# Vector-engine schedule rework: staggered batch statistics, drip-fed rstd chains, a two-group lag for the second layer norm, and bias loads moved to the Pool queue

A Trainium2 kernel in raw Bass, reviewed for correctness before it was run.

## The reference

~~~python
import numpy as np
import jax
import jax.numpy as jnp
def _softmax(x, axis=-1):
    return jax.nn.softmax(x, axis=axis)
def _gelu(x):
    return jax.nn.gelu(x, approximate=True)
def _silu(x):
    return jax.nn.silu(x)
def _sigmoid(x):
    return jax.nn.sigmoid(x)
def _layernorm(x, axis=-1, eps=1e-05):
    m = jnp.mean(x, axis=axis, keepdims=True)
    v = jnp.var(x, axis=axis, keepdims=True)
    return (x - m) / jnp.sqrt(v + eps)
def _scatter_add(tgt, idx, src, axis=0):
    return tgt.at[idx].add(src)
def _segment_sum(src, seg, n):
    return jax.ops.segment_sum(src, seg, n)
kernel_name = 'mk_seq_preln_d1_jaxref_r8_1e9da8'
def setup_inputs(seed: int=0):
    np.random.seed(seed)
    _w = jnp.asarray
    def _L0_attn_setup():
        import jax, jax.numpy as jnp
        import numpy as np
        B, S, D, H = (2, 256, 128, 16)
        DEPTH = D // H
        EPS = 1e-06
        def _split_heads(t):
            b, s, _ = t.shape
            return t.reshape(b, s, H, DEPTH).transpose(0, 2, 1, 3)
        key = jax.random.key(seed)
        ks = jax.random.split(key, 6)
        glorot = lambda k: jax.random.uniform(k, (D, D), jnp.float32, -1.0, 1.0) * np.sqrt(6.0 / (D + D))
        return {'x': jax.random.normal(ks[0], (B, S, D), jnp.float32), 'Wq': glorot(ks[1]), 'bq': jnp.zeros((D,), jnp.float32), 'Wk': glorot(ks[2]), 'bk': jnp.zeros((D,), jnp.float32), 'Wv': glorot(ks[3]), 'bv': jnp.zeros((D,), jnp.float32), 'Wo': glorot(ks[4]), 'bo': jnp.zeros((D,), jnp.float32), 'gamma': jnp.ones((D,), jnp.float32), 'beta': jnp.zeros((D,), jnp.float32)}
    _L0_attn_in = _L0_attn_setup()
    def _L0_ffn_setup():
        import jax, jax.numpy as jnp
        import numpy as np
        CAPACITY_RATIO = 0.75
        key = jax.random.key(seed)
        k1, k2, k3 = jax.random.split(key, 3)
        B, L, D = (4, 1024, 128)
        x = jax.random.normal(k1, (B, L, D), dtype=jnp.float32)
        w_router = jax.random.normal(k2, (D,), dtype=jnp.float32) * 0.02
        w_block = jax.random.normal(k3, (D, D), dtype=jnp.float32) * 0.02
        return {'x': x, 'w_router': w_router, 'w_block': w_block}
    _L0_ffn_in = _L0_ffn_setup()
    _d = {'L0_attn_x': _L0_attn_in['x'], 'L0_attn_Wq': _L0_attn_in['Wq'], 'L0_attn_bq': _L0_attn_in['bq'], 'L0_attn_Wk': _L0_attn_in['Wk'], 'L0_attn_bk': _L0_attn_in['bk'], 'L0_attn_Wv': _L0_attn_in['Wv'], 'L0_attn_bv': _L0_attn_in['bv'], 'L0_attn_Wo': _L0_attn_in['Wo'], 'L0_attn_bo': _L0_attn_in['bo'], 'L0_attn_gamma': _L0_attn_in['gamma'], 'L0_attn_beta': _L0_attn_in['beta'], 'L0_ffn_w_router': _L0_ffn_in['w_router'], 'L0_ffn_w_block': _L0_ffn_in['w_block']}
    _x0 = _d['L0_attn_x']
    _d['L0_attn_x'] = jax.random.normal(jax.random.fold_in(jax.random.key(seed), 1), (4, 1024, 128), dtype=_x0.dtype)
    del _x0
    return _d
def reference(L0_attn_x, L0_attn_Wq, L0_attn_bq, L0_attn_Wk, L0_attn_bk, L0_attn_Wv, L0_attn_bv, L0_attn_Wo, L0_attn_bo, L0_attn_gamma, L0_attn_beta, L0_ffn_w_router, L0_ffn_w_block):
    def _L0_attn_ref(x, Wq, bq, Wk, bk, Wv, bv, Wo, bo, gamma, beta):
        import jax, jax.numpy as jnp
        import numpy as np
        B, S, D, H = (2, 256, 128, 16)
        DEPTH = D // H
        EPS = 1e-06
        def _split_heads(t):
            b, s, _ = t.shape
            return t.reshape(b, s, H, DEPTH).transpose(0, 2, 1, 3)
        b, s, d = x.shape
        q = _split_heads(x @ Wq + bq)
        k = _split_heads(x @ Wk + bk)
        v = _split_heads(x @ Wv + bv)
        q = jax.nn.elu(q) + 1.0
        k = jax.nn.elu(k) + 1.0
        k = k / jnp.sqrt(jnp.sum(k * k, axis=-1, keepdims=True) + EPS)
        scores = jnp.einsum('bhqd,bhkd->bhqk', q, k)
        attn = jnp.einsum('bhqk,bhkd->bhqd', scores, v)
        attn = attn.transpose(0, 2, 1, 3).reshape(b, s, d)
        out = attn @ Wo + bo
        y = x + out
        mu = jnp.mean(y, axis=-1, keepdims=True)
        var = jnp.mean(jnp.square(y - mu), axis=-1, keepdims=True)
        return (y - mu) / jnp.sqrt(var + EPS) * gamma + beta
    def _L0_ffn_ref(x, w_router, w_block):
        import jax, jax.numpy as jnp
        import numpy as np
        CAPACITY_RATIO = 0.75
        B, L, D = x.shape
        k = max(1, int(L * CAPACITY_RATIO))
        scores = jnp.einsum('bld,d->bl', x, w_router)
        _, top_idx = jax.lax.top_k(scores, k)
        selected = jnp.take_along_axis(x, top_idx[:, :, None], axis=1)
        processed = jax.nn.gelu(jnp.einsum('bkd,de->bke', selected, w_block))
        batch_idx = jnp.arange(B)[:, None]
        out = x.at[batch_idx, top_idx].set(processed)
        return out
    x = L0_attn_x
    x = x + _L0_attn_ref(_layernorm(x, axis=-1), L0_attn_Wq, L0_attn_bq, L0_attn_Wk, L0_attn_bk, L0_attn_Wv, L0_attn_bv, L0_attn_Wo, L0_attn_bo, L0_attn_gamma, L0_attn_beta)
    x = x + _L0_ffn_ref(_layernorm(x, axis=-1), L0_ffn_w_router, L0_ffn_w_block)
    return x
_drawn_inputs = setup_inputs
def setup_inputs(seed=0):
    import zlib
    import numpy as np
    out = dict(_drawn_inputs(seed))
    spreads = {'L0_attn_bq': (0.0, 0.1),
     'L0_attn_bk': (0.0, 0.1),
     'L0_attn_bv': (0.0, 0.1),
     'L0_attn_bo': (0.0, 0.1),
     'L0_attn_gamma': (1.0, 0.2),
     'L0_attn_beta': (0.0, 0.1)}
    factors = {}
    for name, (base, spread) in spreads.items():
        noise = np.random.default_rng([zlib.crc32(name.encode()), seed]).standard_normal(out[name].shape)
        drawn = base * np.exp(spread * noise) if base else spread * noise
        out[name] = jnp.asarray(drawn.astype(out[name].dtype))
    for name, factor in factors.items():
        out[name] = (out[name] * factor).astype(out[name].dtype)
    return out
~~~

## The kernel before

This version passed the check below.

~~~python
from contextlib import ExitStack
import concourse.bass as bass
from concourse import mybir
ALU = mybir.AluOpType
ACT = mybir.ActivationFunctionType
F32 = mybir.dt.float32
BF16 = mybir.dt.bfloat16
I32 = mybir.dt.int32
PLAN = dict(XL=1, FILL=12, CR=12, Y=(3, 3, 3, 3, 3, 2, 3, 2),
    pe=[("th","u",0),("q","u",1),("kv","u",1),("vk","b",5),("M","b",5),("y","u",7),("sr","u",10),("th2","u",9),("rank","r",1),("z","u",9)],
    act=[("chT","u",0),("eq","u",1),("n1","b",-1),("ek","u",1),("seed","b",4),("cM","b",5),("sq","u",2),("cv","u",1),("csr","u",10),("ch2","u",9),("crank","r",1),("yn","u",7),("n3","u",8),("gelu","u",9)],
    dve=[("qh","u",1),("mvk","b",5),("kh","u",1),("n1","b",-2),("kn","b",4),("rs","s",7),("cmp","p",0),("sc","u",9),("merge","r",1)],
    pool=[("ks","u",2),("res","u",7),("xb","u",2),("final","r",2),("ties","r",0)])
P = 128
HEADS, DEPTH = 16, 8
LN_EPS = 1e-5
ATTN_EPS = 1e-6
CAPACITY = 0.75
TH = 4
def preln_linear_attention_mod_ffn(nc, x, wq, bq, wk, bk, wv, bv, wo, bo, gamma, beta, w_router, w_block, out):
    B, L, D = x.shape
    assert D == P and HEADS * DEPTH == D and L % (2 * TH * P) == 0
    T = L // P
    U = B * T // TH
    HW = TH * P
    KEEP = max(1, int(L * CAPACITY))
    assert T == 2 * TH
    KRING = 6
    XL = PLAN["XL"]
    Y_BANKS = PLAN["Y"]
    PIECES = 2 * T
    FILL = PLAN["FILL"]
    CR = PLAN["CR"]
    compare_at, compared_in, left = {}, {}, 0
    i = 0
    last_rs = max(lag for st, k, lag in PLAN["dve"] if st == "rs") + U + XL
    while left < B * PIECES:
        ready = min(B, max(0, (i - CR) // 2 + 1)) * PIECES
        n = min(ready - left, FILL if i < last_rs else PIECES)
        compare_at[i] = list(range(left, left + n))
        left += n
        for b in range(B):
            if left >= (b + 1) * PIECES and b not in compared_in:
                compared_in[b] = i
        i += 1
    ROUNDS = i + 6
    def plan(engine):
        for i in range(ROUNDS):
            for stage, kind, lag in PLAN[engine]:
                if kind == "u" and 0 <= i - lag < U:
                    yield i, stage, i - lag
                if kind == "s" and 0 <= i - lag < U + XL:
                    yield i, stage, i - lag
                if kind == "b" and (i - lag) % 2 == 0 and 0 <= (i - lag) // 2 < B:
                    yield i, stage, (i - lag) // 2
                if kind == "r":
                    for b in range(B):
                        if compared_in[b] + lag == i:
                            yield i, stage, b
                if kind == "p":
                    yield i, stage, i
    x_v = x.rearrange("b (t p) d -> b p t d", p=P)
    out_v = out.rearrange("b (t p) d -> b p t d", p=P)
    with ExitStack() as ctx:
        def sb(name, shape, dt=F32):
            return ctx.enter_context(nc.sbuf_tensor(name, shape, dt))
        def sem(name):
            return ctx.enter_context(nc.semaphore(name))
        x_sb = sb("x_sb", [P, B * T, D])
        norm_sb = sb("norm_sb", [P, B * T, D])
        hT = sb("hT", [P, U, HW])
        qT = sb("qT", [P, U, HW])
        exp_q = sb("exp_q", [P, 2, HW])
        exp_k = sb("exp_k", [P, 2, HW])
        k_sb = sb("k_sb", [P, KRING, TH, D])
        k2_sb = sb("k2_sb", [P, 2, TH * HEADS, DEPTH])
        k_add4 = sb("k_add4", [P, 2, TH * HEADS, 4])
        k_add2 = sb("k_add2", [P, 2, TH * HEADS, 2])
        k_ssq = sb("k_ssq", [P, 2, T * HEADS])
        k_seed = sb("k_seed", [P, 2, T * HEADS])
        k_tmp = sb("k_tmp", [P, T * HEADS])
        k_rnorm = sb("k_rnorm", [P, T * HEADS])
        v_sb = sb("v_sb", [P, KRING, TH, D])
        vk_sb = sb("vk_sb", [P, 2, P])
        M_sb = sb("M_sb", [P, B, P])
        yn_sb = sb("yn_sb", [P, 2, TH, D])
        h2T = sb("h2T", [P, 2, HW])
        g_sb = sb("g_sb", [P, B * T, D])
        s_col = sb("s_col", [P, B * T])
        s_row = sb("s_row", [P, B, T * P])
        beats = sb("beats", [P, 2, T, T * P], BF16)
        ties = sb("ties", [P, 2, T, P], BF16)
        rank_sb = sb("rank_sb", [P, 2, T])
        dropped = sb("dropped", [P, 2, T], I32)
        bn1 = sb("bn1", [P, B, T // 2, 6])
        bn2 = sb("bn2", [P, U + XL, T // 2, 6])
        r1 = sb("r1", [P, B, T])
        var1, root1, root1b = sb("var1", [P, B, T]), sb("root1", [P, B, T]), sb("root1b", [P, B, T])
        bits1 = sb("bits1", [P, B, T], I32)
        shift1 = sb("shift1", [P, B, T])
        r2 = sb("r2", [P, U + XL, T])
        shift2 = sb("shift2", [P, U + XL, T])
        var = sb("var", [P, T])
        root = sb("root", [P, T])
        root2 = sb("root2", [P, T])
        bits = sb("bits", [P, T], I32)
        eps1 = sb("eps1", [P, B, T])
        eps2 = sb("eps2", [P, T])
        ident = sb("ident", [P, P])
        lower = sb("lower", [P, P])
        head_mask = sb("head_mask", [P, P])
        minus1 = sb("minus1", [P, 1])
        ones_col = sb("ones_col", [P, 1], BF16)
        ones3 = sb("ones3", [3, HW], BF16)
        wq_sb = sb("wq_sb", [P, P])
        wkv_sb = sb("wkv_sb", [P, 2 * P])
        wo_sb = sb("wo_sb", [P, P])
        wz_sb = sb("wz_sb", [P, P + 1])
        gamma_sb = sb("gamma_sb", [P, P])
        beta_sb = sb("beta_sb", [P, P])
        bias_f = sb("bias_f", [3, 4 * P])
        bias_cut = sb("bias_cut", [3, 4 * P], BF16)
        minus_later = sb("minus_later", [3, 2])
        bias3 = sb("bias3", [3, 4 * P], BF16)
        bank = ctx.enter_context(nc.psum_tensor("bank", [P, 8, HW], F32))
        Q_BANK = 2
        def kv_ps(u):
            return bank[:, 4:6, :].rearrange("p a (t c) -> p (a t) c", c=2 * P)
        def z_ps():
            return bank[:, 6:8, 0:2 * (P + 1)].rearrange("p a (t c) -> p a t c", c=P + 1)
        x_in = [sem(f"x_in{b}") for b in range(2 * B)]
        wq_in, wkv_in, wo_in, wz_in = sem("wq_in"), sem("wkv_in"), sem("wo_in"), sem("wz_in")
        bias_in, gb_in = sem("bias_in"), sem("gb_in")
        out_stored = sem("out_stored")
        pool_chain = sem("pool_chain")
        dve_chain = sem("dve_chain")
        ident_set, lower_set, mask_set = sem("ident_set"), sem("lower_set"), sem("mask_set")
        dve_const, bias_set = sem("dve_const"), sem("bias_set")
        r1_done, h_done, h_done_act = sem("r1_done"), sem("h_done"), sem("h_done_act")
        t_fulls, t_frees = (sem("t0_full"), sem("t1_full")), (sem("t0_free"), sem("t1_free"))
        vk_full, vk_done = sem("vk_full"), sem("vk_done")
        hT_done, q_full, expq_done, q_done = sem("hT_done"), sem("q_full"), sem("expq_done"), sem("q_done")
        kv_full, expk_done, k_done, k2_done = sem("kv_full"), sem("expk_done"), sem("k_done"), sem("k2_done")
        rnorm_done, kn_done, v_done = sem("rnorm_done"), sem("kn_done"), sem("v_done")
        xb_done = sem("xb_done")
        ssq_done, seed_done, ln_done = sem("ssq_done"), sem("seed_done"), sem("ln_done")
        rstd_step, later_set = sem("rstd_step"), sem("later_set")
        y_full, r2_done, yn_done = sem("y_full"), sem("r2_done"), sem("yn_done")
        x1_done, h2_done = sem("x1_done"), sem("h2_done")
        h2T_done, z_full, gelu_done, s_col_done = sem("h2T_done"), sem("z_full"), sem("gelu_done"), sem("s_col_done")
        beats_done, equal_done, ties_done = sem("beats_done"), sem("equal_done"), sem("ties_done")
        dropped_done, merged, final_done = sem("dropped_done"), sem("merged"), sem("final_done")
        t_at, n_at = {}, [0, 0]
        BANK_OF = {"h": 0, "h2": 0, "M": 1, "s": 1, "r": 1}
        for i, stage, n in plan("pe"):
            use = {"th": "h", "th2": "h2", "vk": "M", "sr": "s", "rank": "r"}.get(stage)
            if use:
                t_at[use, n] = n_at[BANK_OF[use]]
                n_at[BANK_OF[use]] += 1
        copies = [[], []]
        for i, stage, n in plan("act"):
            use = {"chT": "h", "ch2": "h2", "cM": "M", "csr": "s", "crank": "r"}.get(stage)
            if use:
                copies[BANK_OF[use]].append(t_at[use, n])
        assert copies == [list(range(n_at[0])), list(range(n_at[1]))], "order"
        def t_bank(use):
            return bank[:, BANK_OF[use[0]], :]
        def stats(bn, group):
            v = bn[:, group].rearrange("p g (e s) -> p (g e) s", s=3)
            return v[:, :, 1], v[:, :, 2]
        def pairs(ap, g):
            return ap[:, 2 * g:2 * g + 2, :].rearrange("p t d -> p d t")
        block = ctx.enter_context(nc.Block())
        @block.sync
        def _(sp):
            for u in range(U):
                b, a = u // 2, TH * (u % 2)
                if u != 1:
                    sp.dma_start(x_sb[:, TH * u:TH * u + TH, :], x_v[b, :, a:a + TH, :]).then_inc(x_in[u], 16)
                if u == 0:
                    sp.dma_start(wq_sb[:], wq).then_inc(wq_in, 16)
                    sp.dma_start(wkv_sb[:, 0:P], wk).then_inc(wkv_in, 16)
                    sp.dma_start(wkv_sb[:, P:2 * P], wv).then_inc(wkv_in, 16)
            for u in range(U):
                sp.wait_ge(final_done, u + 1)
                b, a = u // 2, TH * (u % 2)
                sp.dma_start(out_v[b, :, a:a + TH, :], g_sb[:, TH * u:TH * u + TH, :]).then_inc(out_stored, 16)
            sp.wait_ge(out_stored, 16 * U)
        @block.gpsimd
        def _(pool):
            chain = [0]
            def link(ins):
                chain[0] += 1
                ins.then_inc(pool_chain, 1)
                pool.wait_ge(pool_chain, chain[0])
            link(nc.gpsimd.memset(ident[:], 0.0))
            nc.gpsimd.affine_select(out=ident[:], in_=ident[:], compare_op=ALU.not_equal, fill=1.0, base=0,
                                    pattern=[[-1, P]], channel_multiplier=1).then_inc(ident_set, 1)
            def masks():
                link(nc.gpsimd.memset(minus_later[:], -1.0))
                nc.gpsimd.affine_select(out=minus_later[:], in_=minus_later[:], compare_op=ALU.is_ge, fill=0.0, base=-1,
                                        pattern=[[-1, 2]], channel_multiplier=1).then_inc(later_set, 1)
                link(nc.gpsimd.memset(lower[:], 1.0))
                nc.gpsimd.affine_select(out=lower[:], in_=lower[:], compare_op=ALU.is_gt, fill=0.0, base=0,
                                        pattern=[[1, P]], channel_multiplier=-1).then_inc(lower_set, 1)
                link(nc.gpsimd.memset(head_mask[:], 1.0))
                link(nc.gpsimd.affine_select(out=head_mask[:], in_=head_mask[:], compare_op=ALU.is_ge, fill=0.0, base=0,
                                             pattern=[[-DEPTH, HEADS], [0, DEPTH]], channel_multiplier=1))
                nc.gpsimd.affine_select(out=head_mask[:], in_=head_mask[:], compare_op=ALU.is_ge, fill=0.0,
                                        base=DEPTH - 1, pattern=[[DEPTH, HEADS], [0, DEPTH]],
                                        channel_multiplier=-1).then_inc(mask_set, 1)
            def key_sums(u):
                s, b = u % 2, u // 2
                pool.wait_ge(k2_done, u + 1)
                k2 = k2_sb[:, s]
                o = k_ssq[:, b % 2, s * TH * HEADS:(s + 1) * TH * HEADS]
                link(nc.gpsimd.tensor_tensor(k_add4[:, s], k2[:, :, 0:4], k2[:, :, 4:8], ALU.add))
                link(nc.gpsimd.tensor_tensor(k_add2[:, s], k_add4[:, s, :, 0:2], k_add4[:, s, :, 2:4], ALU.add))
                if u % 2 == 0 and b >= 2:
                    pool.wait_ge(rnorm_done, b - 1)
                link(nc.gpsimd.tensor_tensor(o, k_add2[:, s, :, 0], k_add2[:, s, :, 1], ALU.add))
                nc.gpsimd.tensor_scalar(o, o, 1.0, ATTN_EPS, ALU.mult, ALU.add).then_inc(ssq_done, 1)
            def add_beta(u):
                pool.wait_ge(h_done_act if u % 2 else h_done, u // 2 + 1)
                if u == 0:
                    pool.wait_ge(gb_in, 32)
                a = TH * u
                nc.gpsimd.tensor_tensor(x_sb[:, a:a + TH], x_sb[:, a:a + TH],
                                        beta_sb[:].unsqueeze(1).to_broadcast([P, TH, D]), ALU.add).then_inc(xb_done, 1)
            def residual(u):
                a = TH * u
                pool.wait_ge(yn_done, u + 1)
                link(nc.gpsimd.tensor_tensor(yn_sb[:, u % 2], yn_sb[:, u % 2],
                                             gamma_sb[:].unsqueeze(1).to_broadcast([P, TH, D]), ALU.mult))
                pool.wait_ge(xb_done, u + 1)
                nc.gpsimd.tensor_tensor(x_sb[:, a:a + TH], x_sb[:, a:a + TH], yn_sb[:, u % 2],
                                        ALU.add).then_inc(x1_done, 1)
            def mask_ties(b):
                if b == 0:
                    pool.wait_ge(lower_set, 1)
                pool.wait_ge(equal_done, b + 1)
                t = ties[:, b % 2]
                nc.gpsimd.tensor_tensor(t, t, lower[:].unsqueeze(1).to_broadcast([P, T, P]), ALU.mult).then_inc(ties_done, 1)
            def final(u):
                a = TH * u
                pool.wait_ge(merged, u // 2 + 1)
                nc.gpsimd.tensor_tensor(g_sb[:, a:a + TH], g_sb[:, a:a + TH], x_sb[:, a:a + TH],
                                        ALU.add).then_inc(final_done, 1)
            masks()
            for i, stage, n in plan("pool"):
                if stage == "final":
                    final(2 * n)
                    final(2 * n + 1)
                else:
                    dict(ks=key_sums, xb=add_beta, res=residual, ties=mask_ties)[stage](n)
        @block.scalar
        def _(act):
            nc.scalar.preload_act_table_set("natural_log_exp_and_others")
            act.dma_start(x_sb[:, TH:T, :], x_v[0, :, TH:T, :]).then_inc(x_in[1], 16)
            for n, vec in enumerate((bq, bk, bv, bo)):
                act.dma_start(bias_f[:, n * P:(n + 1) * P], vec.partition_broadcast(3)).then_inc(bias_in, 16)
            act.dma_start(beta_sb[:], beta.partition_broadcast(P)).then_inc(gb_in, 16)
            act.dma_start(gamma_sb[:], gamma.partition_broadcast(P)).then_inc(gb_in, 16)
            act.dma_start(wo_sb[:], wo).then_inc(wo_in, 16)
            act.dma_start(wz_sb[:, 0:P], w_block).then_inc(wz_in, 16)
            act.dma_start(wz_sb[:, P:P + 1], w_router.unsqueeze(1)).then_inc(wz_in, 16)
            def normalise1(b):
                act.wait_ge(r1_done, 1 if b == 0 else 2)
                for t in range(TH, T):
                    last = nc.scalar.activation(norm_sb[:, T * b + t], x_sb[:, T * b + t], ACT.Identity,
                                                bias=shift1[:, b, t:t + 1], scale=r1[:, b, t:t + 1])
                last.then_inc(h_done_act, 1)
            def copy_hT(u):
                act.wait_ge(t_fulls[BANK_OF["h"]], t_at["h", u] + 1)
                nc.scalar.copy(hT[:, u], t_bank(("h", u))).then_inc(t_frees[0], 1)
            def exp_q_half(u):
                act.wait_ge(q_full, u + 1)
                if u == 0:
                    act.wait_ge(dve_const, 1)
                if u >= 2:
                    act.wait_ge(q_done, u - 1)
                nc.scalar.activation(exp_q[:, u % 2], bank[:, Q_BANK, :], ACT.Exp,
                                     bias=minus1[:, 0:1]).then_inc(expq_done, 1)
            def exp_k_half(u):
                act.wait_ge(kv_full, u + 1)
                if u >= 2:
                    act.wait_ge(k_done, u - 1)
                nc.scalar.activation(exp_k[:, u % 2].rearrange("p (t d) -> p t d", d=D), kv_ps(u)[:, :, 0:P], ACT.Exp,
                                     bias=minus1[:, 0:1]).then_inc(expk_done, 1)
            def copy_v(u):
                act.wait_ge(k_done, u + 1)
                if u >= KRING:
                    act.wait_ge(vk_full, (u - KRING) // 2 + 1)
                nc.scalar.copy(v_sb[:, u % KRING], kv_ps(u)[:, :, P:2 * P]).then_inc(v_done, 1)
            def square_k(u):
                act.wait_ge(k_done, u + 1)
                if u >= 2:
                    act.wait_ge(ssq_done, u - 1)
                nc.scalar.activation(k2_sb[:, u % 2].rearrange("p h e -> p (h e)"),
                                     k_sb[:, u % KRING].rearrange("p t d -> p (t d)"), ACT.Square).then_inc(k2_done, 1)
            def seed_norms(b):
                act.wait_ge(ssq_done, 2 * b + 2)
                if b >= 2:
                    act.wait_ge(rnorm_done, b - 1)
                nc.scalar.activation(k_seed[:, b % 2], k_ssq[:, b % 2], ACT.Ln).then_inc(ln_done, 1)
                act.wait_ge(ln_done, b + 1)
                nc.scalar.activation(k_seed[:, b % 2], k_seed[:, b % 2], ACT.Exp, scale=-0.5).then_inc(seed_done, 1)
            def copy_M(b):
                act.wait_ge(t_fulls[BANK_OF["M"]], t_at["M", b] + 1)
                nc.scalar.copy(M_sb[:, b], t_bank(("M", b))[:, P:2 * P]).then_inc(t_frees[1], 1)
            def y_norm(u):
                act.wait_ge(r2_done, u + 1)
                if u >= 2:
                    act.wait_ge(x1_done, u - 1)
                for t in range(TH):
                    last = nc.scalar.activation(yn_sb[:, u % 2, t], bank[:, Y_BANKS[u], t * P:(t + 1) * P],
                                                ACT.Identity, bias=shift2[:, u, t:t + 1], scale=r2[:, u, t:t + 1])
                last.then_inc(yn_done, 1)
            def normalise3(u):
                act.wait_ge(r2_done, u + XL + 1)
                for t in range(TH):
                    g, c = u + XL, TH + t
                    last = nc.scalar.activation(norm_sb[:, TH * u + t], x_sb[:, TH * u + t], ACT.Identity,
                                                bias=shift2[:, g, c:c + 1], scale=r2[:, g, c:c + 1])
                last.then_inc(h2_done, 1)
            def copy_h2T(u):
                act.wait_ge(t_fulls[BANK_OF["h2"]], t_at["h2", u] + 1)
                if u >= 2:
                    act.wait_ge(z_full, u - 1)
                nc.scalar.copy(h2T[:, u % 2], t_bank(("h2", u))).then_inc(t_frees[0], 1)
            def gelu(u):
                act.wait_ge(z_full, u + 1)
                act.wait_ge(s_col_done, u + 1)
                nc.scalar.activation(g_sb[:, TH * u:TH * u + TH].rearrange("p (a t) d -> p a t d", a=2),
                                     z_ps()[:, :, :, 0:P], ACT.Gelu_apprx_tanh).then_inc(gelu_done, 1)
            def copy_s_row(u):
                act.wait_ge(t_fulls[BANK_OF["s"]], t_at["s", u] + 1)
                a = HW * (u % 2)
                nc.scalar.copy(s_row[:, u // 2, a:a + HW], t_bank(("s", u))).then_inc(t_frees[1], 1)
            def copy_rank(b):
                act.wait_ge(t_fulls[BANK_OF["r"]], t_at["r", b] + 1)
                if b >= 2:
                    act.wait_ge(dropped_done, b - 1)
                nc.scalar.copy(rank_sb[:, b % 2], t_bank(("r", b))[:, 0:T]).then_inc(t_frees[1], 1)
            normalise1(0)
            for i, stage, n in plan("act"):
                if stage == "n1":
                    if n:
                        normalise1(n)
                else:
                    dict(chT=copy_hT, eq=exp_q_half, ek=exp_k_half, seed=seed_norms, cM=copy_M, sq=square_k, cv=copy_v,
                         csr=copy_s_row, ch2=copy_h2T, crank=copy_rank, yn=y_norm, n3=normalise3, gelu=gelu)[stage](n)
        @block.vector
        def _(dve):
            chain = [0]
            def link(ins):
                chain[0] += 1
                ins.then_inc(dve_chain, 1)
                dve.wait_ge(dve_chain, chain[0])
            nc.vector.memset(ones_col[:], 1.0)
            nc.vector.memset(ones3[:], 1.0)
            nc.vector.memset(minus1[:], -1.0).then_inc(dve_const, 1)
            nc.vector.memset(eps1[:], LN_EPS)
            nc.vector.memset(eps2[:, 0:TH], ATTN_EPS)
            link(nc.vector.memset(eps2[:, TH:T], LN_EPS))
            BIAS_STEPS = 6
            rstd_at = [0]
            RSTD_STEPS = 13
            def rstd(n, mean, m2, eps, v, y, t, i, r, shift):
                if n:
                    dve.wait_ge(rstd_step, rstd_at[0])
                if n == 0:
                    ins = nc.vector.scalar_tensor_tensor(out=v, in0=m2, scalar=1.0 / D, in1=eps, op0=ALU.mult, op1=ALU.add)
                elif n == 1:
                    ins = nc.vector.tensor_scalar(i, v.bitcast(I32), 1, None, ALU.logical_shift_right)
                elif n == 2:
                    ins = nc.vector.tensor_scalar(y.bitcast(I32), i, -1.0, float(0x5f3759df), ALU.mult, ALU.add)
                elif n == RSTD_STEPS - 1:
                    ins = nc.vector.scalar_tensor_tensor(out=shift, in0=mean, scalar=-1.0, in1=r, op0=ALU.mult, op1=ALU.mult)
                elif n % 3 == 0:
                    ins = nc.vector.tensor_tensor(t, y, y, ALU.mult)
                elif n % 3 == 1:
                    ins = nc.vector.scalar_tensor_tensor(out=t, in0=t, scalar=-0.5, in1=v, op0=ALU.mult, op1=ALU.mult)
                else:
                    ins = nc.vector.scalar_tensor_tensor(out=r if n == RSTD_STEPS - 2 else y, in0=t, scalar=1.5, in1=y,
                                                         op0=ALU.add, op1=ALU.mult)
                if n < RSTD_STEPS - 1:
                    rstd_at[0] += 1
                    ins.then_inc(rstd_step, 1)
                return ins
            def bn_x(b, g):
                if g % 2 == 0:
                    dve.wait_ge(x_in[2 * b + g // 2], 16)
                return nc.vector.bn_stats(bn1[:, b, g, :], pairs(x_sb, T // 2 * b + g))
            def rstd1(n, b0, b1):
                v = bn1[:, b0:b1].rearrange("p b g (e s) -> p b (g e) s", s=3)
                cols = (a[:, b0:b1] for a in (eps1, var1, root1, root1b, bits1, r1, shift1))
                return rstd(n, v[:, :, :, 1], v[:, :, :, 2], *cols)
            def bias_step(n):
                if n == 0:
                    dve.wait_ge(bias_in, 16 * 4)
                    dve.wait_ge(later_set, 1)
                else:
                    dve.wait_ge(dve_chain, chain[0])
                if n == 0:
                    ins = nc.vector.tensor_scalar(bias_f[:, 0:2 * P], bias_f[:, 0:2 * P], 1.0, None, ALU.add)
                elif n == 5:
                    nc.vector.tensor_copy(bias3[:], bias_f[:]).then_inc(bias_set, 1)
                    return
                elif n % 2:
                    ins = nc.vector.tensor_copy(bias_cut[:], bias_f[:])
                else:
                    ins = nc.vector.scalar_tensor_tensor(out=bias_f[:], in0=bias_cut[:],
                                                         scalar=minus_later[:, n // 2 - 1:n // 2], in1=bias_f[:],
                                                         op0=ALU.mult, op1=ALU.add)
                chain[0] += 1
                ins.then_inc(dve_chain, 1)
            def normalise1(b):
                dve.wait_ge(r1_done, 1 if b == 0 else 2)
                mean, _ = stats(bn1, b)
                for t in range(TH):
                    last = nc.vector.tensor_scalar(norm_sb[:, T * b + t], x_sb[:, T * b + t], mean[:, t:t + 1],
                                                   r1[:, b, t:t + 1], ALU.subtract, ALU.mult)
                last.then_inc(h_done, 1)
            def q_half(u):
                dve.wait_ge(expq_done, u + 1)
                nc.vector.scalar_tensor_tensor(out=qT[:, u], in0=exp_q[:, u % 2], scalar=1.0,
                                               in1=bank[:, Q_BANK, :], op0=ALU.min, op1=ALU.max).then_inc(q_done, 1)
            def k_half(u):
                dve.wait_ge(expk_done, u + 1)
                if u >= KRING:
                    dve.wait_ge(vk_full, (u - KRING) // 2 + 1)
                nc.vector.scalar_tensor_tensor(out=k_sb[:, u % KRING],
                                               in0=exp_k[:, u % 2].rearrange("p (t d) -> p t d", d=D), scalar=1.0,
                                               in1=kv_ps(u)[:, :, 0:P], op0=ALU.min, op1=ALU.max).then_inc(k_done, 1)
            def key_norms(b):
                dve.wait_ge(seed_done, b + 1)
                if b:
                    dve.wait_ge(kn_done, b)
                r, n = k_seed[:, b % 2], k_ssq[:, b % 2]
                link(nc.vector.tensor_tensor(k_tmp[:], r, r, ALU.mult))
                link(nc.vector.scalar_tensor_tensor(out=k_tmp[:], in0=k_tmp[:], scalar=-0.5, in1=n, op0=ALU.mult, op1=ALU.mult))
                nc.vector.scalar_tensor_tensor(out=k_rnorm[:], in0=k_tmp[:], scalar=1.5, in1=r, op0=ALU.add,
                                               op1=ALU.mult).then_inc(rnorm_done, 1)
                dve.wait_ge(rnorm_done, b + 1)
                a = 2 * b % KRING
                k = k_sb[:, a:a + 2].rearrange("p u t (h e) -> p (u t h) e", e=DEPTH)
                nc.vector.tensor_tensor(k, k, k_rnorm[:].unsqueeze(2).to_broadcast([P, T * HEADS, DEPTH]),
                                        ALU.mult).then_inc(kn_done, 1)
            def mask_vk(b):
                if b == 0:
                    dve.wait_ge(mask_set, 1)
                dve.wait_ge(vk_full, b + 1)
                nc.vector.tensor_tensor(vk_sb[:, b % 2], t_bank(("M", b))[:, 0:P], head_mask[:], ALU.mult).then_inc(vk_done, 1)
            def row_stats(s):
                if s < U:
                    dve.wait_ge(y_full, s + 1)
                    y = bank[:, Y_BANKS[s], :].rearrange("p (t d) -> p t d", d=D)
                    for g in range(TH // 2):
                        last = nc.vector.bn_stats(bn2[:, s, g, :], pairs(y, g))
                if s >= XL:
                    u = s - XL
                    dve.wait_ge(x1_done, u + 1)
                    for g in range(TH // 2):
                        last = nc.vector.bn_stats(bn2[:, s, TH // 2 + g, :], pairs(x_sb, TH // 2 * u + g))
                link(last)
            def rstd2(n, s):
                c0, c1 = 0 if s < U else TH, T if s >= XL else TH
                ins = rstd(n, *(a[:, c0:c1] for a in (*stats(bn2, s), eps2, var, root, root2, bits, r2[:, s], shift2[:, s])))
                if n == RSTD_STEPS - 1:
                    ins.then_inc(r2_done, 1)
            def score_cols(u):
                dve.wait_ge(z_full, u + 1)
                nc.vector.tensor_copy(s_col[:, TH * u:TH * u + TH].rearrange("p (a t) -> p a t", a=2),
                                      z_ps()[:, :, :, P]).then_inc(s_col_done, 1)
            def compare(b, n):
                s, J = b % 2, n // 2
                s_J = s_col[:, T * b:T * (b + 1)]
                if n == 0:
                    dve.wait_ge(t_frees[BANK_OF["s"]], t_at["s", 2 * b + 1] + 1)
                    if b >= 2:
                        dve.wait_ge(t_fulls[BANK_OF["r"]], t_at["r", b - 2] + 1)
                    nc.vector.tensor_tensor(ties[:, s], s_row[:, b].rearrange("p (t i) -> p t i", i=P),
                                            s_J.unsqueeze(2).to_broadcast([P, T, P]), ALU.is_equal).then_inc(equal_done, 1)
                elif n % 2:
                    a = P * (J + 1)
                    last = nc.vector.tensor_scalar(beats[:, s, J, 0:a], s_row[:, b, 0:a], s_J[:, J:J + 1], None, ALU.is_lt)
                    if n == PIECES - 1:
                        last.then_inc(beats_done, 1)
                else:
                    a = P * J
                    nc.vector.tensor_scalar(beats[:, s, J - 1, a:], s_row[:, b, a:], s_J[:, J - 1:J], None, ALU.is_le)
            def merge(b):
                dve.wait_ge(t_frees[BANK_OF["r"]], t_at["r", b] + 1)
                nc.vector.tensor_scalar(dropped[:, b % 2], rank_sb[:, b % 2], KEEP - 0.5, None, ALU.is_gt).then_inc(dropped_done, 1)
                dve.wait_ge(dropped_done, b + 1)
                dve.wait_ge(gelu_done, 2 * b + 2)
                nc.vector.copy_predicated(g_sb[:, T * b:T * (b + 1)],
                                          dropped[:, b % 2].unsqueeze(2).to_broadcast([P, T, D]),
                                          norm_sb[:, T * b:T * (b + 1)]).then_inc(merged, 1)
            for g in range(T // 2):
                last = bn_x(0, g)
            link(last)
            for n in range(RSTD_STEPS):
                last = rstd1(n, 0, 1)
            last.then_inc(r1_done, 1)
            normalise1(0)
            for n in range(BIAS_STEPS):
                bias_step(n)
            for b in range(1, B):
                for g in range(T // 2):
                    last = bn_x(b, g)
            link(last)
            for n in range(RSTD_STEPS):
                last = rstd1(n, 1, B)
            last.then_inc(r1_done, 1)
            normalise1(1)
            for i, stage, n in plan("dve"):
                if stage == "n1":
                    if n > 1:
                        normalise1(n)
                elif stage == "rs":
                    row_stats(n)
                    pieces = compare_at.get(i, [])
                    for c in range(max(RSTD_STEPS, len(pieces))):
                        if c < RSTD_STEPS:
                            rstd2(c, n)
                        if c < len(pieces):
                            compare(pieces[c] // PIECES, pieces[c] % PIECES)
                elif stage == "cmp":
                    if i >= last_rs:
                        for p in compare_at.get(i, []):
                            compare(p // PIECES, p % PIECES)
                else:
                    dict(qh=q_half, kh=k_half, kn=key_norms, mvk=mask_vk, sc=score_cols, merge=merge)[stage](n)
        @block.tensor
        def _(pe):
            def take_t(use):
                if t_at[use] >= 1:
                    pe.wait_ge(t_frees[BANK_OF[use[0]]], t_at[use])
            def transpose_h(u):
                pe.wait_ge(h_done_act if u % 2 else h_done, u // 2 + 1)
                if u == 0:
                    pe.wait_ge(ident_set, 1)
                take_t(("h", u))
                for t in range(TH):
                    last = nc.tensor.transpose(t_bank(("h", u))[:, t * P:(t + 1) * P], norm_sb[:, TH * u + t], ident[:])
                last.then_inc(t_fulls[0], 1)
            def q_proj(u):
                pe.wait_ge(t_frees[BANK_OF["h"]], t_at["h", u] + 1)
                if u == 0:
                    pe.wait_ge(wq_in, 16)
                    pe.wait_ge(bias_set, 1)
                    pe.wait_ge(dve_const, 1)
                if u >= 1:
                    pe.wait_ge(q_done, u)
                o = bank[:, Q_BANK, :]
                nc.tensor.matmul(o, wq_sb[:], hT[:, u], start=True, stop=False)
                nc.tensor.matmul(o, bias3[:, 0:P], ones3[:], start=False, stop=True).then_inc(q_full, 1)
            def kv_proj(u):
                if u == 0:
                    pe.wait_ge(wkv_in, 32)
                if u >= 1:
                    pe.wait_ge(v_done, u)
                for t in range(TH):
                    o = kv_ps(u)[:, t, :]
                    nc.tensor.matmul(o, hT[:, u, t * P:(t + 1) * P], wkv_sb[:], start=True, stop=False)
                    last = nc.tensor.matmul(o, ones3[:, 0:P], bias3[:, P:3 * P], start=False, stop=True)
                last.then_inc(kv_full, 1)
            def attention_matrix(b):
                pe.wait_ge(kn_done, b + 1)
                pe.wait_ge(v_done, 2 * b + 2)
                take_t(("M", b))
                o = t_bank(("M", b))
                for t in range(T):
                    u = 2 * b + t // TH
                    last = nc.tensor.matmul(o[:, 0:P], v_sb[:, u % KRING, t % TH], k_sb[:, u % KRING, t % TH], start=(t == 0), stop=(t == T - 1))
                last.then_inc(vk_full, 1)
            def attention_out(b):
                if b == 0:
                    pe.wait_ge(wo_in, 16)
                pe.wait_ge(vk_done, b + 1)
                nc.tensor.matmul(t_bank(("M", b))[:, P:2 * P], vk_sb[:, b % 2], wo_sb[:], start=True, stop=True).then_inc(t_fulls[1], 1)
            def y_half(u):
                b = u // 2
                pe.wait_ge(t_frees[BANK_OF["M"]], t_at["M", b] + 1)
                pe.wait_ge(q_done, u + 1)
                earlier = [w for w in range(u) if Y_BANKS[w] == Y_BANKS[u]]
                if earlier:
                    pe.wait_ge(yn_done, earlier[-1] + 1)
                elif Y_BANKS[u] == Q_BANK:
                    pe.wait_ge(q_done, U)
                elif Y_BANKS[u] in (4, 5):
                    pe.wait_ge(v_done, U)
                for t in range(TH):
                    o = bank[:, Y_BANKS[u], t * P:(t + 1) * P]
                    nc.tensor.matmul(o, qT[:, u, t * P:(t + 1) * P], M_sb[:, b], start=True, stop=False)
                    nc.tensor.matmul(o, hT[:, u, t * P:(t + 1) * P], ident[:], start=False, stop=False)
                    last = nc.tensor.matmul(o, ones3[:, 0:P], bias3[:, 3 * P:4 * P], start=False, stop=True)
                last.then_inc(y_full, 1)
            def transpose_h2(u):
                pe.wait_ge(h2_done, u + 1)
                take_t(("h2", u))
                for t in range(TH):
                    last = nc.tensor.transpose(t_bank(("h2", u))[:, t * P:(t + 1) * P], norm_sb[:, TH * u + t], ident[:])
                last.then_inc(t_fulls[0], 1)
            def z_half(u):
                pe.wait_ge(t_frees[BANK_OF["h2"]], t_at["h2", u] + 1)
                if u == 0:
                    pe.wait_ge(wz_in, 32)
                if u >= 1:
                    pe.wait_ge(gelu_done, u)
                    pe.wait_ge(s_col_done, u)
                for t in range(TH):
                    last = nc.tensor.matmul(z_ps()[:, t // 2, t % 2, :], h2T[:, u % 2, t * P:(t + 1) * P], wz_sb[:],
                                            start=True, stop=True)
                last.then_inc(z_full, 1)
            def score_rows(u):
                pe.wait_ge(s_col_done, u + 1)
                take_t(("s", u))
                for t in range(TH):
                    n = TH * u + t
                    last = nc.tensor.transpose(t_bank(("s", u))[:, t * P:(t + 1) * P],
                                               s_col[:, n:n + 1].to_broadcast([P, P]), ident[:])
                last.then_inc(t_fulls[1], 1)
            def rank(b):
                s = b % 2
                pe.wait_ge(beats_done, b + 1)
                pe.wait_ge(ties_done, b + 1)
                take_t(("r", b))
                o = t_bank(("r", b))
                for i in range(T):
                    for J in range(T):
                        nc.tensor.matmul(o[:, i:i + 1], beats[:, s, J, i * P:(i + 1) * P], ones_col[:],
                                         start=(J == 0), stop=False)
                    last = nc.tensor.matmul(o[:, i:i + 1], ties[:, s, i], ones_col[:], start=False, stop=True)
                last.then_inc(t_fulls[1], 1)
            for i, stage, n in plan("pe"):
                if stage == "vk":
                    attention_matrix(n)
                elif stage == "M":
                    attention_out(n)
                else:
                    dict(th=transpose_h, q=q_proj, kv=kv_proj, y=y_half, sr=score_rows, th2=transpose_h2, z=z_half,
                         rank=rank)[stage](n)
_INS = ['L0_attn_x', 'L0_attn_Wq', 'L0_attn_bq', 'L0_attn_Wk', 'L0_attn_bk', 'L0_attn_Wv', 'L0_attn_bv', 'L0_attn_Wo',
        'L0_attn_bo', 'L0_attn_gamma', 'L0_attn_beta', 'L0_ffn_w_router', 'L0_ffn_w_block']
_OUTS = [((4, 1024, 128), 'float32')]
def kernel(**inputs):
    import numpy as _np
    import concourse.bacc as _bacc
    from concourse import mybir as _mybir
    from concourse.bass_utils import run_bass_kernel_spmd as _run
    nc = _bacc.Bacc("TRN2", target_bir_lowering=False, num_devices=1)
    arrays, args = {}, []
    for name in _INS:
        a = _np.ascontiguousarray(inputs[name])
        arrays[f"in_{name}_dram"] = a
        args.append(nc.dram_tensor(f"in_{name}_dram", a.shape, _mybir.dt.from_np(a.dtype), kind="ExternalInput").ap())
    for i, (shape, dtype) in enumerate(_OUTS):
        dt = _mybir.dt.from_np(_np.dtype(dtype))
        args.append(nc.dram_tensor(f"out_{i}_dram", shape, dt, kind="ExternalOutput").ap())
    preln_linear_attention_mod_ffn(nc, *args)
    r = _run(nc, [arrays], core_ids=[0])
    got = tuple(r.results[0][f"out_{i}_dram"] for i in range(len(_OUTS)))
    return got[0]
~~~

## The change

The change shortens the Vector engine's critical path. First-norm statistics are split into three groups (batch 0, batch 1, batches 2 and 3), with the bias cutting interleaved into batch 0's rstd chain. Each 13-step rstd chain after those of batches 0 and 1 is queued in `pend` and issued a few steps at a time between other stages, with comparison pieces from `todo` mixed in. `XL` grows to 2, so the statistics of the residual trail those of the attention output by two groups, and the stages `n3`, `th2`, `ch2`, `z`, `gelu`, `sc`, `sr` and `csr` move one round back. The bias vectors are now loaded from the Pool queue, so the Activation queue reaches its work sooner.

~~~diff
--- before.py
+++ after.py
@@ -5,12 +5,12 @@
 ACT = mybir.ActivationFunctionType
 F32 = mybir.dt.float32
 BF16 = mybir.dt.bfloat16
 I32 = mybir.dt.int32
-PLAN = dict(XL=1, FILL=12, CR=12, Y=(3, 3, 3, 3, 3, 2, 3, 2),
-    pe=[("th","u",0),("q","u",1),("kv","u",1),("vk","b",5),("M","b",5),("y","u",7),("sr","u",10),("th2","u",9),("rank","r",1),("z","u",9)],
-    act=[("chT","u",0),("eq","u",1),("n1","b",-1),("ek","u",1),("seed","b",4),("cM","b",5),("sq","u",2),("cv","u",1),("csr","u",10),("ch2","u",9),("crank","r",1),("yn","u",7),("n3","u",8),("gelu","u",9)],
-    dve=[("qh","u",1),("mvk","b",5),("kh","u",1),("n1","b",-2),("kn","b",4),("rs","s",7),("cmp","p",0),("sc","u",9),("merge","r",1)],
+PLAN = dict(XL=2, FILL=12, CR=12, CS=2, Y=(3, 3, 3, 3, 3, 2, 3, 2),
+    pe=[("th","u",0),("q","u",1),("kv","u",1),("vk","b",5),("M","b",5),("y","u",7),("sr","u",11),("th2","u",10),("rank","r",1),("z","u",10)],
+    act=[("chT","u",0),("eq","u",1),("n1","b",-1),("ek","u",1),("seed","b",4),("cM","b",5),("sq","u",2),("cv","u",1),("csr","u",11),("ch2","u",10),("crank","r",1),("yn","u",7),("n3","u",9),("gelu","u",10)],
+    dve=[("mvk","b",5),("rs","s",7),("r1","1",1),("qh","u",1),("kh","u",1),("re","p",0),("n1","b",-2),("kn","b",4),("cmp","p",0),("sc","u",10),("merge","r",1)],
     pool=[("ks","u",2),("res","u",7),("xb","u",2),("final","r",2),("ties","r",0)])
 P = 128
 HEADS, DEPTH = 16, 8
 LN_EPS = 1e-5
@@ -56,8 +56,10 @@
                 if kind == "r":
                     for b in range(B):
                         if compared_in[b] + lag == i:
                             yield i, stage, b
+                if kind == "1" and i == lag:
+                    yield i, stage, 0
                 if kind == "p":
                     yield i, stage, i
     x_v = x.rearrange("b (t p) d -> b p t d", p=P)
     out_v = out.rearrange("b (t p) d -> b p t d", p=P)
@@ -192,15 +194,17 @@
             def link(ins):
                 chain[0] += 1
                 ins.then_inc(pool_chain, 1)
                 pool.wait_ge(pool_chain, chain[0])
+            for n, vec in enumerate((bq, bk, bv, bo)):
+                pool.dma_start(bias_f[:, n * P:(n + 1) * P], vec.partition_broadcast(3)).then_inc(bias_in, 16)
             link(nc.gpsimd.memset(ident[:], 0.0))
             nc.gpsimd.affine_select(out=ident[:], in_=ident[:], compare_op=ALU.not_equal, fill=1.0, base=0,
                                     pattern=[[-1, P]], channel_multiplier=1).then_inc(ident_set, 1)
+            link(nc.gpsimd.memset(minus_later[:], -1.0))
+            nc.gpsimd.affine_select(out=minus_later[:], in_=minus_later[:], compare_op=ALU.is_ge, fill=0.0, base=-1,
+                                    pattern=[[-1, 2]], channel_multiplier=1).then_inc(later_set, 1)
             def masks():
-                link(nc.gpsimd.memset(minus_later[:], -1.0))
-                nc.gpsimd.affine_select(out=minus_later[:], in_=minus_later[:], compare_op=ALU.is_ge, fill=0.0, base=-1,
-                                        pattern=[[-1, 2]], channel_multiplier=1).then_inc(later_set, 1)
                 link(nc.gpsimd.memset(lower[:], 1.0))
                 nc.gpsimd.affine_select(out=lower[:], in_=lower[:], compare_op=ALU.is_gt, fill=0.0, base=0,
                                         pattern=[[1, P]], channel_multiplier=-1).then_inc(lower_set, 1)
                 link(nc.gpsimd.memset(head_mask[:], 1.0))
@@ -256,17 +260,15 @@
         @block.scalar
         def _(act):
             nc.scalar.preload_act_table_set("natural_log_exp_and_others")
             act.dma_start(x_sb[:, TH:T, :], x_v[0, :, TH:T, :]).then_inc(x_in[1], 16)
-            for n, vec in enumerate((bq, bk, bv, bo)):
-                act.dma_start(bias_f[:, n * P:(n + 1) * P], vec.partition_broadcast(3)).then_inc(bias_in, 16)
             act.dma_start(beta_sb[:], beta.partition_broadcast(P)).then_inc(gb_in, 16)
             act.dma_start(gamma_sb[:], gamma.partition_broadcast(P)).then_inc(gb_in, 16)
             act.dma_start(wo_sb[:], wo).then_inc(wo_in, 16)
             act.dma_start(wz_sb[:, 0:P], w_block).then_inc(wz_in, 16)
             act.dma_start(wz_sb[:, P:P + 1], w_router.unsqueeze(1)).then_inc(wz_in, 16)
             def normalise1(b):
-                act.wait_ge(r1_done, 1 if b == 0 else 2)
+                act.wait_ge(r1_done, min(b + 1, 3))
                 for t in range(TH, T):
                     last = nc.scalar.activation(norm_sb[:, T * b + t], x_sb[:, T * b + t], ACT.Identity,
                                                 bias=shift1[:, b, t:t + 1], scale=r1[:, b, t:t + 1])
                 last.then_inc(h_done_act, 1)
@@ -415,9 +417,9 @@
                                                          op0=ALU.mult, op1=ALU.add)
                 chain[0] += 1
                 ins.then_inc(dve_chain, 1)
             def normalise1(b):
-                dve.wait_ge(r1_done, 1 if b == 0 else 2)
+                dve.wait_ge(r1_done, min(b + 1, 3))
                 mean, _ = stats(bn1, b)
                 for t in range(TH):
                     last = nc.vector.tensor_scalar(norm_sb[:, T * b + t], x_sb[:, T * b + t], mean[:, t:t + 1],
                                                    r1[:, b, t:t + 1], ALU.subtract, ALU.mult)
@@ -502,32 +504,58 @@
                 last = bn_x(0, g)
             link(last)
             for n in range(RSTD_STEPS):
                 last = rstd1(n, 0, 1)
+                if 5 <= n < 5 + BIAS_STEPS and PLAN.get("BI", 1):
+                    bias_step(n - 5)
             last.then_inc(r1_done, 1)
             normalise1(0)
-            for n in range(BIAS_STEPS):
-                bias_step(n)
-            for b in range(1, B):
-                for g in range(T // 2):
-                    last = bn_x(b, g)
+            for g in range(T // 2):
+                last = bn_x(1, g)
             link(last)
             for n in range(RSTD_STEPS):
-                last = rstd1(n, 1, B)
+                last = rstd1(n, 1, 2)
+                if n < BIAS_STEPS and not PLAN.get("BI", 1):
+                    bias_step(n)
             last.then_inc(r1_done, 1)
             normalise1(1)
+            pend = []
+            todo = []
+            def steps(k):
+                for _ in range(k):
+                    if pend:
+                        f, a = pend.pop(0)
+                        f(*a)
+                        if todo:
+                            p = todo.pop(0)
+                            compare(p // PIECES, p % PIECES)
+            def r1_step(n):
+                last = rstd1(n, 2, B)
+                if n == RSTD_STEPS - 1:
+                    last.then_inc(r1_done, 1)
             for i, stage, n in plan("dve"):
+                if stage not in ("rs", "re", "r1"):
+                    steps(PLAN["CS"])
                 if stage == "n1":
                     if n > 1:
                         normalise1(n)
+                elif stage == "r1":
+                    steps(99)
+                    for b in range(2, B):
+                        for g in range(T // 2):
+                            last = bn_x(b, g)
+                    link(last)
+                    pend += [(r1_step, (c,)) for c in range(RSTD_STEPS)]
                 elif stage == "rs":
+                    steps(99)
                     row_stats(n)
-                    pieces = compare_at.get(i, [])
-                    for c in range(max(RSTD_STEPS, len(pieces))):
-                        if c < RSTD_STEPS:
-                            rstd2(c, n)
-                        if c < len(pieces):
-                            compare(pieces[c] // PIECES, pieces[c] % PIECES)
+                    todo += compare_at.get(i, [])
+                    pend += [(rstd2, (c, n)) for c in range(RSTD_STEPS)]
+                elif stage == "re":
+                    steps(99)
+                    while todo:
+                        p = todo.pop(0)
+                        compare(p // PIECES, p % PIECES)
                 elif stage == "cmp":
                     if i >= last_rs:
                         for p in compare_at.get(i, []):
                             compare(p // PIECES, p % PIECES)
~~~

## The check

The check is the build for the chip, then a run in the instruction-level simulator with its race detector on. The run must end, and the outputs must be finite and agree with the reference within bounds. The ways it can end:

A. it passes
B. a data race: two accesses to the same memory (SBUF, PSUM or DRAM) that nothing orders, a PSUM bank conflict among them
C. a semaphore race: a wait that different increments can meet, or an increment or clear that is not ordered with a wait and can change what the wait sees
D. deadlock or hang: instructions wait on each other for ever, whether the build finds the cycle, the simulator stops, or the run times out
E. NaN or inf turns up in an output or on the way
F. wrong values: finite, but they differ from the reference by more than the check allows
G. a read of memory that was never written or still holds another tile's data, or an access out of bounds
H. the build refuses the kernel: no space, an operand or instruction that the hardware rules do not allow, or a check of the builder such as low-precision accumulation
I. the chip stops the program with an error

## The review, before the run

Constants: U=8, T=8, PIECES=16, XL=2. `rs` runs in rounds 7..16 and `last_rs`=17. The piece counts are 12, 4, 12, 4, 12, 4, 16 in rounds 12..18. Hence `compared_in` = 13, 15, 17, 18 and ROUNDS = 25, while the last stage, `final(3)`, falls in round 20.

**Least trusted: the new Vector order.** `rs` now precedes `qh`/`kh`, and comparisons start in the round that produces their row.
- Round 7: `mvk(1)` comes first, so PE can run `M(1)` and then `y(0)`. `row_stats(0)` needs `y_full` 1. PE's earlier work that round needs `q_done` 6, `v_done` 6 and `kn_done` 2, all from round 6. `kh(6)` follows and frees `cv(6)`. Flushing `re` then gives `r2_done` 1 to `yn(0)`. No cycle.
- Rounds 9 and 11 have the same shape: `vk(b)` needs `kn(b)` from the previous round.
- Round 12: `compare(0,0)` waits for `csr(1)`, also in round 12. `csr(1)` needs `sr(1)`, which needs `s_col_done` 2 from `sc(1)` in round 11. Activation's work before it (`yn(4)`, `n3(2)`, `gelu(1)`) needs `r2_done` 5 and `s_col_done` 2, also from round 11. Rounds 14, 16 and 18 repeat this with `csr(3)`, `csr(5)`, `csr(7)`.
- `rank(0..3)` runs in rounds 14, 16, 18, 19. Its `ties` and `beats` finish one round earlier.

**Bank order assert.** Bank 0 is h in rounds 0..7, then h2 in 10..17. In bank 1, `vk(3)` precedes `sr(0)` in round 11 and `sr` precedes `rank` in rounds 14, 16, 18. Activation copies in the same order.

**Queue bookkeeping.** `steps` pops in order, and `re` runs `steps(99)` and drains `todo` every round, so nothing crosses a round. Rounds 12..16 go through `todo`; 17 and 18 go through `cmp` under `i >= last_rs`. All 64 pieces are issued once and in order, so `beats_done` still sits on each batch's last piece.

**rstd chains.** Every step after the first waits `rstd_step` at the count so far. The next chain's step 0 overwrites `var` only after step 12 has waited for step 11. The waits on `rstd_step` from step to step matter because the Trainium skill's VectorE page says program order alone does not protect a read after a write. `link(last)` still separates `bn_stats` from step 0.

**r1_done.** Three increments against `min(b + 1, 3)`. The third comes in round 1's `re`, before Vector's n1(2) in round 2 and Activation's in round 3. `add_beta` changes `x_sb` only after `h_done`/`h_done_act`, which follow `bn_x`.

**XL=2.** `bn2`, `r2` and `shift2` are sized `U + XL`. Groups 0 and 1 use columns 0:4 and groups 8 and 9 use 4:8, so no unwritten statistic is read. `normalise3` waits `u + XL + 1`; `rs(u+2)` falls in its own round, u+9. `x1_done` u+1 comes from two rounds earlier.

**Bias path.** Four Pool DMAs total 64 on `bias_in`, and Vector waits 64. The Trainium skill's DMA page requires the full count, which this is. `minus_later` is linked before `later_set`. Steps n=5..10 cover all six `bias_step` calls, each chained on `dve_chain`. Pool waits for nothing from Vector there.

**PSUM.** The Trainium skill's PSUM page forbids two engines in one bank and quadrant at once. Y banks go `row_stats`, `r2_done`, `yn`, `yn_done`, next `y`. The first `y` in bank 2 waits `q_done` 8. Z banks go `sc`, then `gelu`, and the next `z` waits for both. KV banks keep their old guards.

**Reuse.** `beats`/`ties` slots wait for `rank(b-2)`; the k/v ring waits for `vk_full`.

**Space and numerics.** SBUF grows by a few hundred bytes, to about 199 KiB of the 208 KiB usable. The arithmetic is unchanged.

Chances: A 91, B 3, C 1, D 2, E 0.5, F 1, G 0.5, H 0.5, I 0.5.

Forecast: A

## The result

The version passed the check.

## An earlier try

An earlier version of this change deadlocked:

~~~text
DeadlockException: Deadlock detected!
simulate(): machine quiescent with 22 timeline(s) still parked — deadlock:
  core 0 I-1367: parked on DeviceAcquire { device: Engine { engine: PE, component: WAIT_STAGE }, role: OTHER, parts: DeviceParts { mask: 65535, mode: 0 } }
  core 0 I-1367: parked on SemWait { wait: SyncWait { sync_type: semaphore, id: 130, ant_name: Some("vk_done"), wait_mode: sem_ge_imm, wait_value: Some(2), wait_reg: None }, receive_overhead_ns: 29 }
  core 0 I-1369: parked on DeviceAcquire { device: Engine { engine: PE, component: WAIT_STAGE }, role: OTHER, parts: DeviceParts { mask: 65535, mode: 0 } }
  core 0 I-154: parked on SemWait { wait: SyncWait { sync_type: semaphore, id: 138, ant_name: Some("k2_done"), wait_mode: sem_ge_imm, wait_value: Some(6), wait_reg: None }, receive_overhead_ns: 35 }
  core 0 I-156: parked on DeviceAcquire { device: Engine { engine: Pool, component: WAIT_STAGE }, role: OTHER, parts: DeviceParts { mask: 65535, mode: 0 } }
  core 0 I-158: parked on DeviceAcquire { device: Engine { engine: Pool, component: WAIT_STAGE }, role: OTHER, parts: DeviceParts { mask: 65535, mode: 0 } }
[cut]
~~~

From that version to this one:

~~~diff
--- before.py
+++ after.py
@@ -9,7 +9,7 @@
 PLAN = dict(XL=2, FILL=12, CR=12, CS=2, Y=(3, 3, 3, 3, 3, 2, 3, 2),
     pe=[("th","u",0),("q","u",1),("kv","u",1),("vk","b",5),("M","b",5),("y","u",7),("sr","u",11),("th2","u",10),("rank","r",1),("z","u",10)],
     act=[("chT","u",0),("eq","u",1),("n1","b",-1),("ek","u",1),("seed","b",4),("cM","b",5),("sq","u",2),("cv","u",1),("csr","u",11),("ch2","u",10),("crank","r",1),("yn","u",7),("n3","u",9),("gelu","u",10)],
-    dve=[("rs","s",7),("r1","1",1),("qh","u",1),("kh","u",1),("re","p",0),("mvk","b",5),("n1","b",-2),("kn","b",4),("cmp","p",0),("sc","u",10),("merge","r",1)],
+    dve=[("mvk","b",5),("rs","s",7),("r1","1",1),("qh","u",1),("kh","u",1),("re","p",0),("n1","b",-2),("kn","b",4),("cmp","p",0),("sc","u",10),("merge","r",1)],
     pool=[("ks","u",2),("res","u",7),("xb","u",2),("final","r",2),("ties","r",0)])
 P = 128
 HEADS, DEPTH = 16, 8
~~~

## Which parts matter

Each of these was run through the same check:

- the change without its part at lines 60 to 196 (from `if kind == "p":`) of the kernel before: deadlocked ("DeadlockException: Deadlock detected! / simulate(): machine quiescent with 15 timeline(s) still parked — deadlock: /   core 0 I-100: parked on DeviceAcquire { device: Engine { engine: Pool, component: WAIT_STAGE }, role: OTHER, parts: DeviceParts { mask: 65535, mode: 0 } }")
- the change without its part at lines 199 to 202 (from `def masks():`) of the kernel before: passed the check
- the change without its part at lines 260 to 268 (from `for n, vec in enumerate((bq, bk, bv, bo)):`) of the kernel before: failed with a data race ("RaceCondition: Single-core race (core 0) / WRITE(bias_f) without proper synchronization with prior op WRITE(bias_f) that updates bias_in to 16, but this WRITE only waited on bias_in >= 0. Both are SDMA packets (numbered per (queue, engine) ring, over the whole run, in the order their producers registered them): prior is packets on SWDGE queue 0 (qPoolDynamic) engines 0,1,2 (#0 on engine 0); current is packets on HWDGE queue of Activation (qActDynamicHW) engines 0,1,2 (#1 on engine 0): different DMA queues, and nothing but a waited semaphore orders packet")

## Why

**Vector before PE in round 7.** This place is decided by the earlier try. There the `dve` list began `("rs","s",7)` and had `("mvk","b",5)` only after `("re","p",0)`.

In round 7 PE's order is `vk(1)`, `M(1)`, `y(0)`. Vector's order was `row_stats(0)` first and `mvk(1)` later. `row_stats(0)` waits with `dve.wait_ge(y_full, s + 1)`, which `y(0)` raises. PE never got there, because `M(1)` stands before `y(0)` and waits with `pe.wait_ge(vk_done, b + 1)`, value 2, which only `mvk(1)` raises.

The message shows that PE wait: `vk_done`, `wait_value: Some(2)`. Activation's `cM(1)` precedes `sq(5)`, so Pool's `ks(5)` also stays parked at `k2_done` 6. Vector's own wait lies in the cut part and is inferred from code order. With `mvk` first in the list, which is the only edit between the two versions, `M(1)` and `y(0)` can run while Vector waits for `y_full`.

**Comparisons in the round that makes their row.** In round 12, `compare(0,0)` waits on `t_frees` for `csr(1)` of the same round. Activation's `csr(1)` stands before `yn(5)`, the next stage that needs `r2_done` from Vector's unfinished chain. On PE, `y(5)` precedes `sr(1)`, so `row_stats(5)` is served first. Putting `yn` ahead of `csr` in the `act` list would close a cycle by code order (not run).

**Queued chains.** `pend` holds at most one chain, because `rs` and `r1` call `steps(99)` before adding another and `re` empties it each round. Each step past the first still waits on `rstd_step`, so stages issued between two steps do not loosen the chain. `link(last)` still separates `bn_stats` from step 0.

**Third `r1_done`.** It is raised in round 1's `re`. Vector normalises batch 2 in round 2 and Activation in round 3, both under `min(b + 1, 3)`. On Activation, the old `1 if b == 0 else 2` would let batch 2's wait pass on the second increment, which does not itself cover the `r1` and `shift1` that it reads (though `cv(1)` in round 2 has already waited for `k_done` 2, which `kh(1)` raises after that chain); Vector issues its own batch 2 after the chain, whose step 12 has already waited for `r1`. No run tests that alone: the run that kept Activation's old wait also kept its bias loads and stopped on those.

**Bias loads.** Four Pool loads give 64, and `bias_step(0)` waits `16 * 4`. Leaving out the Activation side's removal put loads of `bias_f` on both queues, and the detector reported two unordered writes. With eight loads on one semaphore, 64 would also no longer mean that one set has landed.

Leaving out the part from `if kind == "p":` removes both the `kind == "1"` branch and the Pool loads, and that run deadlocked. In code order the bias wait is met first: `bias_in` stays at 0, inside batch 0's chain and before `r1_done` is raised. A missing branch alone would leave `r1_done` at 2, and `normalise1(2)` would wait for 3 for ever (not run).

**`minus_later`.** Leaving it inside `masks()` passed. `masks()` is called before any other Pool work after `ident` and began with these two instructions, so the order of Pool's instructions is the same either way.

**`XL` = 2.** `rs(u+2)` runs in round u+9, the round of `normalise3(u)`, which waits `u + XL + 1`. Its `x1_done` comes from round u+7. `bn2`, `r2` and `shift2` are sized by `U + XL`, and the column range follows the same constant.

Not settled: other values of `CS`, the `BI` = 0 path, and each half of the joined parts on its own.

## On a chip

The pass does not show how late the bias vectors arrive. The Trainium skill's SBUF page says Pool-issued descriptors cannot be written while Vector holds the shared port pair in a 2-port mode; by the code late loads hold up `bias_step(0)`, which waits for the full 64, and with it the rest of batch 0's chain. No chip run is shown.

## The review in hindsight

The review was right. The deciding step was "Round 7: `mvk(1)` comes first, so PE can run `M(1)` and then `y(0)`", which is exactly the order that the earlier try had the other way round and deadlocked on. The count "Four Pool DMAs total 64 on `bias_in`, and Vector waits 64" names the point that the doubled loads break.

One small inaccuracy: "SBUF grows by a few hundred bytes". Two groups instead of one add 96 bytes per partition in `bn2` and 32 each in `r2` and `shift2`, 160 in all. Nothing hung on it.

## What to carry to other kernels

When a stage moves forward in one in-order engine's list, write that round's list beside the lists of the engines it trades with. For every wait, check that the engine which raises the semaphore has no earlier instruction waiting for something that now comes later; here one entry's place decided between a deadlock and a pass. When loads move from one queue to another, check that the old issue is gone: two sets writing one buffer with no semaphore wait between them are unordered, and their shared count no longer proves which set has landed.
